# A change to a kernel

A Trainium2 kernel in raw Bass. Each change is traced through the code before it is run; then its result is given, and at the end why.

## The inputs

From the reference program:

~~~python
kernel_name = 'mk_gnn_ffn_d1_gnn_r32_81eb0f'
~~~

The reference program's inputs, by name, type and shape:

~~~text
x: float32 [3125, 256]
src: int32 [53125]
dst: int32 [53125]
edge_weight: float32 [53125]
L0_gnn_c1_w1: float32 [256, 256]
L0_gnn_c1_b1: float32 [256]
L0_gnn_c1_w2: float32 [256, 256]
L0_gnn_c1_b2: float32 [256]
L0_gnn_c1_g: float32 [256]
L0_gnn_c1_b: float32 [256]
L0_gnn_bn1_g: float32 [256]
L0_gnn_bn1_b: float32 [256]
L0_gnn_c2_w1: float32 [256, 256]
L0_gnn_c2_b1: float32 [256]
L0_gnn_c2_w2: float32 [256, 256]
L0_gnn_c2_b2: float32 [256]
L0_gnn_c2_g: float32 [256]
L0_gnn_c2_b: float32 [256]
L0_gnn_bn2_g: float32 [256]
L0_gnn_bn2_b: float32 [256]
L0_ffn_gate_w: float32 [256, 8]
L0_ffn_gate_b: float32 [8]
L0_ffn_w1: float32 [8, 256, 1024]
L0_ffn_b1: float32 [8, 1024]
L0_ffn_w2: float32 [8, 1024, 256]
L0_ffn_b2: float32 [8, 256]
~~~

## The kernel

This version passes the check below. Parts that the changes do not touch are left out, as marked.

~~~python
from contextlib import ExitStack
import numpy as np
import concourse.bass as bass
from concourse import mybir
F32 = mybir.dt.float32
I32 = mybir.dt.int32
U32 = mybir.dt.uint32
ALU = mybir.AluOpType
ACT = mybir.ActivationFunctionType
AX_X = mybir.AxisListType.X
P = 128
EPS = 1e-5
FLT_MAX = float(np.finfo(np.float32).max)
NAN_TO_NUM_INF = 1e4
def gnn_moe_program(nc, x, src, dst, ew, conv, gate_w, gate_b, w1, b1, w2, b2, out):
    N, D = x.shape
    (E,) = src.shape
    NE, _, F = w1.shape
    H = D // P
    TILES = -(-N // P)
    TAIL = N - (TILES - 1) * P
    NPAD = TILES * P
    CHUNKS = -(-E // P)
    GROUPS = -(-CHUNKS // P)
    CROSS = TILES - 1
    BLOCK = 8
    GROUP = 4
    BODY = 2 * BLOCK
    ITER = CHUNKS // BODY
    BLOCKS = CHUNKS // BLOCK
    NGROUP = CHUNKS // GROUP
    XGROUP = CROSS // GROUP
    assert CROSS <= 24 and 96 + CHUNKS <= 512
    assert CHUNKS % BODY == 0 and CROSS % GROUP == 0 and H == 2
    NB = -(-N // 512)
    EARLY = [-(-(CHUNKS * 512 * (j + 1) // N + 8 + GROUP) // BODY) for j in range(NB)]
    EARLY = [i for i in EARLY if i <= ITER - 3]
    FT = F // P
    CAP = max(1, -(-5 * N // (4 * NE)))
    ESLOT = 512
    ST = ESLOT // P
    ROW = 2 * D + 2
    FAR = 1 << 20
    assert CAP <= ESLOT
    XG = [(0, 4), (4, 10), (10, 16), (16, 22), (22, TILES)]
    h_dram = [nc.dram_tensor(f"h{l}", (N, D), F32, kind="Internal").ap() for l in range(2)]
    ebuf = nc.dram_tensor("expert_rows", (NE * ESLOT, ROW), F32, kind="Internal").ap()
    with ExitStack() as ctx:
        def sb(name, shape, dt=F32):
            return ctx.enter_context(nc.sbuf_tensor(name, shape, dt))
        def sem(name):
            return ctx.enter_context(nc.semaphore(name))
        rows = sb("rows", [P, TILES, ROW])
        xnT = sb("xnT", [P, H, NPAD])
        aggT = sb("aggT", [P, H, NPAD + P])
        zT = sb("zT", [P, H, NPAD])
        msgs = sb("msgs", [P, BODY, D])
        S = sb("S", [P, 2 * GROUP, P])
        edges = aggT[:, :, :].rearrange("p h n -> p (h n)")
        GE = GROUPS * P
        metaI = edges[:, 0:2 * GE].bitcast(I32).rearrange("p (k g e) -> p k g e", k=2, e=P)
        metaF = edges[:, 2 * GE:5 * GE].rearrange("p (k g e) -> p k g e", k=3, e=P)
        relT = edges[:, 5 * GE:6 * GE].rearrange("p (g e) -> p g e", e=P)
        metaE = sb("metaE", [P, 3, CHUNKS + BLOCK])
        metaX = sb("metaX", [P, 3, CROSS])
        idx_x = sb("idx_x", [P, CROSS], I32)
# ... lines 67 to 73 left out
        iota_f = sb("iota_f", [P, P])
        bound_i = sb("bound_i", [P, CROSS], I32)
        bound = sb("bound", [P, CROSS])
        gt_first, pick = (
            edges[:, 6 * GE + P + k * GROUPS * CROSS:6 * GE + P + (k + 1) * GROUPS * CROSS].rearrange("p (g u) -> p g u", g=GROUPS)
            for k in range(2))
        nfar = sb("nfar", [P, GROUPS])
        ident = sb("ident", [P, P])
        upper = sb("upper", [P, P])
        ones = sb("ones", [P, P])
        wc = sb("wc", [P, 2, 2, H, D])
        b1row = sb("b1row", [P, 2, D])
        colsrc = S[:, 2 * GROUP - 1, :]
        farW = edges[:, 7 * GE:8 * GE].rearrange("p (g e) -> p g e", e=P)
        far = edges[:, 8 * GE:9 * GE].rearrange("p (g e) -> p g e", e=P)
        cols = sb("cols", [P, P])
        gw = sb("gw", [P, H, NE])
        gb = sb("gb", [P, NE])
        we1 = sb("we1", [P, 2, H, F])
        we2 = sb("we2", [P, 2, FT, D])
        be2 = sb("be2", [P, 2, D])
        st = sb("st", [P, TILES, 6])
        mv = sb("mv", [P, TILES, 2])
# ... lines 97 to 106 left out
        bsc = sb("bsc", [P, H])
        bms = sb("bms", [P, H])
        bof = sb("bof", [P, H])
        lg, ex, hot, tot, cum = (
            xnT[:, 1, NPAD - (k + 1) * TILES * NE:NPAD - k * TILES * NE].rearrange("p (t e) -> p t e", e=NE) for k in range(5))
        rank_i = sb("rank_i", [P, NE], I32)
        rank = sb("rank", [P, NE])
        base_i = sb("base_i", [P, NE], I32)
# ... lines 115 to 119 left out
        tok_i = sb("tok_i", [P, TILES], I32)
        tok_f = sb("tok_f", [P, TILES])
        slot_i = sb("slot_i", [P, TILES], I32)
        xf, zf, af = (t[:, :, :].rearrange("p h n -> p (h n)") for t in (xnT, zT, aggT))
        hid = [b[:, 0:FT * ESLOT].rearrange("p (f s) -> p f s", f=FT) for b in (xf, zf)]
        inT = [b[:, FT * ESLOT:(FT + H) * ESLOT].rearrange("p (h s) -> p h s", h=H) for b in (xf, zf)]
        erow = [af[:, i * ST * ROW:(i + 1) * ST * ROW].rearrange("p (s r) -> p s r", s=ST) for i in range(2)]
        yv = af[:, 2 * ST * ROW:2 * ST * ROW + D]
        ymask = af[:, 2 * ST * ROW + D:2 * ST * ROW + 2 * D]
        ya = af[:, 2 * ST * ROW + 2 * D:2 * ST * ROW + 3 * D]
        yo = msgs[:, 0:4, :]
        fill = we1[:, 1, 0, 0:ROW]
        bank = [ctx.enter_context(nc.psum_tensor(f"bank{i}", [P, 512], F32)) for i in range(8)]
        x_in = [sem(f"x_in{g}") for g in range(len(XG))]
        meta_zero = sem("meta_zero")
# ... lines 135 to 161 left out
        pool_go = sem("pool_go")
# ... lines 163 to 186 left out
        slots_ready = sem("slots_ready")
        x1_stored = sem("x1_stored")
        dispatched = sem("dispatched")
        w_in = [sem(f"w_in{i}") for i in range(2)]
        erow_in = [sem(f"erow_in{i}") for i in range(2)]
        pe_in = sem("pe_in")
        in_out = sem("in_out")
        pe_hid = sem("pe_hid")
        hid_out = sem("hid_out")
        pe_y = sem("pe_y")
        y_read = sem("y_read")
        y_ready = sem("y_ready")
        y_sent = [sem(f"y_sent{i}") for i in range(4)]
        def expert_bias(e, f):
            return cols[:, e * FT + f:e * FT + f + 1]
        B2, G, B, BNG, BNB = range(5)
        VEC = NE * FT
        def vec(l, which, h=None):
            c = VEC + (l * 5 + which) * H
            return cols[:, c:c + H] if h is None else cols[:, c + h:c + h + 1]
        PAIRS = [(2 * j, min(2, TILES - 2 * j)) for j in range(-(-TILES // 2))]
        NP = len(PAIRS)
        EDGES_AT = 3
        WIDTH = [min(512, N - 512 * j) for j in range(NB)]
        ZEROED = 2 * GROUP
        ACC = ZEROED + CHUNKS
        T_BANKS = ((6, 7), (5, 6, 7))
        H_BANKS = (4, 5, 0, 1)
        BACK_BANKS = (0, 1, 3, 4)
        STORES = len(XG) + 1
        xt = x[0:(TILES - 1) * P, :].rearrange("(t p) d -> p t d", p=P)
        block = ctx.enter_context(nc.Block())
        @block.sync
        def _(sp):
            def load_x(g):
                a, b = XG[g]
                if b == TILES:
                    sp.wait_ge(tail_zero, 1)
                    sp.dma_start(rows[0:TAIL, TILES - 1, D:2 * D], x[(TILES - 1) * P:, :]).then_inc(x_in[g], 16)
                    b -= 1
                sp.dma_start(rows[:, a:b, D:2 * D], xt[:, a:b, :]).then_inc(x_in[g], 16)
            load_x(1)
            whole, rest = CHUNKS - 1 - (GROUPS - 1) * P, E - (CHUNKS - 1) * P
            sp.wait_ge(meta_zero, 4)
            for ap, to in ((src, metaI[:, 0]), (dst, metaI[:, 1]), (ew, metaF[:, 2])):
                g3, cut = (GROUPS - 1) * P * P, (CHUNKS - 1) * P
                sp.dma_start(to[:, 0:GROUPS - 1, :], ap[0:g3].rearrange("(g c e) -> c g e", c=P, e=P)).then_inc(meta_in, 16)
                sp.dma_start(to[0:whole, GROUPS - 1, :], ap[g3:cut].rearrange("(c e) -> c e", e=P)).then_inc(meta_in, 16)
                sp.dma_start(to[whole:whole + 1, GROUPS - 1, 0:rest], ap[cut:E].rearrange("(c e) -> c e", c=1)).then_inc(meta_in, 16)
            for g in range(2, len(XG)):
                load_x(g)
            def load_expert(e):
                sp.dma_start(we1[:, e % 2], w1[e].rearrange("(h p) f -> p h f", p=P)).then_inc(w_in[e % 2], 16)
                sp.dma_start(we2[:, e % 2], w2[e].rearrange("(f p) n -> p f n", p=P)).then_inc(w_in[e % 2], 16)
                sp.dma_start(be2[:, e % 2, :], b2[e:e + 1, :].partition_broadcast(P)).then_inc(w_in[e % 2], 16)
            for l in range(2):
                ht = h_dram[l][0:(TILES - 1) * P, :].rearrange("(t p) d -> p t d", p=P)
                for a, b in XG:
                    sp.wait_ge(h_out, l * NP + -(-b // 2))
                    if b == TILES:
                        b -= 1
                        sp.dma_start(h_dram[l][b * P:, :], rows[0:TAIL, b, 0:D]).then_inc(h_stored, 16)
                    sp.dma_start(ht[:, a:b, :], rows[:, a:b, 0:D]).then_inc(h_stored, 16)
                if l == 0:
                    load_expert(0)
                    sp.wait_ge(fill_ready, 2)
                    with sp.Fori(0, NE * ST, 1) as i:
                        sp.wait_ge(acc_done, i * BLOCK + (ZEROED + BLOCK))
                        sp.dma_start(ebuf[bass.ds(i * P, P), :], fill).then_inc(filled, 16)
                    sp.wait_ge(filled, 16 * NE * ST)
                    load_expert(1)
            ot = out[0:(TILES - 1) * P, :].rearrange("(t p) d -> p t d", p=P)
            for a, b in XG:
                sp.wait_ge(x1_ready, -(-b // 2))
                if b == TILES:
                    b -= 1
                    sp.dma_start(out[b * P:, :], rows[0:TAIL, b, D:2 * D]).then_inc(x1_stored, 16)
                sp.dma_start(ot[:, a:b, :], rows[:, a:b, D:2 * D]).then_inc(x1_stored, 16)
            sp.wait_ge(dispatched, 16 * TILES)
            for e in range(NE):
                if e >= 2:
                    sp.wait_ge(y_ready, ST * (e - 1))
                    for i in range(4):
                        sp.wait_ge(y_sent[i], 16 * (e - 1))
                sp.dma_start(erow[e % 2], ebuf[e * ESLOT:(e + 1) * ESLOT, :].rearrange("(s p) r -> p s r", p=P)).then_inc(erow_in[e % 2], 16)
                if e >= 2:
                    load_expert(e)
            for i in range(4):
                sp.wait_ge(y_sent[i], 16 * (NE * ST // 4))
        @block.gpsimd
        def _(pool):
            nc.gpsimd.memset(metaI[:, 0, GROUPS - 1, :], 0).then_inc(meta_zero, 1)
            nc.gpsimd.memset(metaI[:, 1, GROUPS - 1, :], NPAD + P).then_inc(meta_zero, 1)
            nc.gpsimd.memset(metaF[:, 2, GROUPS - 1, :], 0.0).then_inc(meta_zero, 1)
            nc.gpsimd.memset(colsrc, 0.0).then_inc(meta_zero, 1)
            nc.gpsimd.iota(iota_i[:, :], [[1, P]], base=0, channel_multiplier=0).then_inc(consts, 1)
            nc.gpsimd.iota(bound_i[:, :], [[P, CROSS]], base=P, channel_multiplier=0).then_inc(consts, 1)
            nc.gpsimd.iota(rank_i[:, :], [[-1, NE]], base=NE, channel_multiplier=0).then_inc(consts, 1)
            nc.gpsimd.iota(base_i[:, :], [[ESLOT, NE]], base=0, channel_multiplier=0).then_inc(consts, 1)
            nc.gpsimd.iota(tok_i[:, :], [[P, TILES]], base=0, channel_multiplier=1).then_inc(consts, 1)
            nc.gpsimd.memset(ident[:, :], 0.0).then_inc(consts, 1)
            nc.gpsimd.memset(upper[:, :], 1.0).then_inc(consts, 1)
            nc.gpsimd.memset(ones[:, :], 1.0).then_inc(consts, 1)
            pool.wait_ge(consts, 8)
            nc.gpsimd.affine_select(out=ident[:, :], in_=ident[:, :], compare_op=ALU.not_equal, fill=1.0, base=0,
# ... lines 292 to 312 left out
            for l in range(2):
# ... lines 314 to 331 left out
                with pool.If(late > 0):
                    pool.wait_ge(acc_done, (l + 1) * ACC)
                    for u in range(CROSS):
# ... lines 335 to 340 left out
                        if u % GROUP == GROUP - 1:
                            pool.wait_ge(x_got, 16 * (l * CROSS + u + 1))
            pool.wait_ge(filled, 16 * NE * ST)
            pool.wait_ge(slots_ready, 1)
            for t in range(TILES):
                nc.gpsimd.indirect_dma_start(
                    out=ebuf, out_offset=bass.IndirectOffsetOnAxis(ap=slot_i[:, t:t + 1], axis=0),
                    in_=rows[:, t, :], in_offset=None, bounds_check=NE * ESLOT - 1, oob_is_err=False,
                ).then_inc(dispatched, 16)
            pool.wait_ge(x1_stored, 16 * STORES)
            for i in range(NE * ST):
                e, s = divmod(i, ST)
                pool.wait_ge(y_ready, i + 1)
                nc.gpsimd.indirect_dma_start(
                    out=out, out_offset=bass.IndirectOffsetOnAxis(ap=erow[e % 2][:, s, 2 * D:2 * D + 1].bitcast(I32), axis=0),
                    in_=yo[:, i % 4, :], in_offset=None, bounds_check=N - 1, oob_is_err=False,
                ).then_inc(y_sent[i % 4], 16)
        @block.tensor
        def _(pe):
            pe.wait_ge(consts, 10)
            def rows_to_T(n, j):
                t, w = PAIRS[j]
                pe.wait_ge(rows_norm, n * TILES + t + w)
                B = T_BANKS[n]
                if j >= len(B):
                    pe.wait_ge(tr_out, n * NP + j + 1 - len(B))
                for h in range(H):
                    for k in range(w):
                        mm = nc.tensor.transpose(bank[B[j % len(B)]][:, h * 256 + k * P:h * 256 + (k + 1) * P],
                                                 rows[:, t + k, h * P:(h + 1) * P], ident[:, :])
                mm.then_inc(pe_tr, 1)
            def h_rows(l, j):
                t, w = PAIRS[j]
# ... lines 374 to 386 left out
            def z_blocks(first, end):
                for n in range(first * H, end * H):
                    j, fo = divmod(n, H)
                    if n >= 4:
                        pe.wait_ge(z_out, l * NB * H + n - 3)
                    for h in range(H):
                        mm = nc.tensor.matmul(bank[4 + n % 4][:, 0:WIDTH[j]], wc[:, l, 1, h, fo * P:(fo + 1) * P],
                                              aggT[:, h, 512 * j:512 * j + WIDTH[j]], start=(h == 0), stop=(h == H - 1))
                    mm.then_inc(pe_z, 1)
# ... lines 396 to 476 left out
            for j in range(NP + 2):
# ... lines 478 to 484 left out
                for k in range(w):
                    o = bank[2][:, (t + k) * NE:(t + k + 1) * NE]
                    for h in range(H):
                        mm = nc.tensor.matmul(o, aggT[:, h, (t + k) * P:(t + k + 1) * P], gw[:, h, :], start=(h == 0), stop=(h == H - 1))
            mm.then_inc(pe_gate, 1)
            pe.wait_ge(hot_ready, 1)
            hots = hot[:, :, :].rearrange("p t e -> p (t e)")
            nc.tensor.matmul(bank[3][:, 0:TILES * NE], upper[:, :], hots, start=True, stop=True)
            nc.tensor.matmul(bank[4][:, 0:TILES * NE], ones[:, :], hots, start=True, stop=True).then_inc(pe_rank, 1)
            def expert_in(e):
                pe.wait_ge(erow_in[e % 2], 16 * (e // 2 + 1))
                for h in range(H):
                    for s in range(ST):
                        mm = nc.tensor.transpose(bank[h][:, s * P:(s + 1) * P], erow[e % 2][:, s, h * P:(h + 1) * P], ident[:, :])
                mm.then_inc(pe_in, 1)
            expert_in(0)
            for e in range(NE):
                pe.wait_ge(in_out, e + 1)
                pe.wait_ge(w_in[e % 2], 48 * (e // 2 + 1))
                for f in range(FT):
                    n = e * FT + f
                    if n >= 3:
                        pe.wait_ge(hid_out, n - 2)
                    for h in range(H):
                        mm = nc.tensor.matmul(bank[2 + n % 3][:, 0:CAP], we1[:, e % 2, h, f * P:(f + 1) * P], inT[e % 2][:, h, 0:CAP],
                                              start=(h == 0), stop=(h == H - 1))
                    mm.then_inc(pe_hid, 1)
                if e + 1 < NE:
                    expert_in(e + 1)
                pe.wait_ge(hid_out, (e + 1) * FT)
                for s in range(ST):
                    n = e * ST + s
                    if n >= 3:
                        pe.wait_ge(y_read, n - 2)
                    o = bank[5 + n % 3][:, 0:D]
                    for f in range(FT):
                        mm = nc.tensor.matmul(o, hid[e % 2][:, f, s * P:(s + 1) * P], we2[:, e % 2, f, :], start=(f == 0), stop=(f == FT - 1))
                    mm.then_inc(pe_y, 1)
        @block.scalar
        def _(act):
            def layernorm_sqrt(n, g):
                a, b = XG[g]
                act.wait_ge(var_ready, n * len(XG) + g + 1)
                nc.scalar.activation(sq[:, a:b], sd[:, a:b], ACT.Sqrt).then_inc(sqrt_done, 1)
            def T_out(n, to, j):
                t, w = PAIRS[j]
                act.wait_ge(pe_tr, n * NP + j + 1)
                nc.scalar.copy(to[:, :, t * P:(t + w) * P],
                               bank[T_BANKS[n][j % len(T_BANKS[n])]][:, :].rearrange("p (h n) -> p h n", h=H)[:, :, 0:w * P]).then_inc(tr_out, 1)
            def h_rows_out(l, j):
                t, w = PAIRS[j]
                act.wait_ge(h_sum, l * NP + j + 1)
                nc.scalar.activation(rows[:, t:t + w, 0:D], rows[:, t:t + w, 0:D], ACT.Relu).then_inc(h_out, 1)
            def z_out_blocks(first, end):
                for n in range(first * H, end * H):
                    j, fo = divmod(n, H)
                    act.wait_ge(pe_z, l * NB * H + n + 1)
                    nc.scalar.activation(zT[:, fo, 512 * j:512 * j + WIDTH[j]], bank[4 + n % 4][:, 0:WIDTH[j]], ACT.Identity,
                                         bias=vec(l, B2, fo)).then_inc(z_out, 1)
# ... lines 544 to 557 left out
            def stage(b, c0):
                nc.scalar.copy(idx_now[:, b, :], metaE[:, 0, bass.ds(c0, BLOCK)])
                nc.scalar.copy(relw_now[:, b, :, :], metaE[:, 1:3, bass.ds(c0, BLOCK)]).then_inc(staged, 1)
# ... lines 561 to 585 left out
            for l in range(2):
# ... lines 587 to 606 left out
                for k in range(2):
# ... lines 608 to 610 left out
                    for n in range(NB * H):
                        j, fo = divmod(n, H)
                        a = zT[:, fo, 512 * j:512 * j + WIDTH[j]]
                        if k == 0:
                            nc.scalar.activation(a, a, ACT.Relu, bias=bof[:, fo:fo + 1], scale=bsc[:, fo:fo + 1]).then_inc(y_out, 1)
                        elif l == 0:
                            nc.scalar.activation(a, a, ACT.Relu, bias=bof[:, fo:fo + 1], scale=bsc[:, fo:fo + 1]).then_inc(act_in, 1)
                        else:
                            act.wait_ge(res_mul, n + 1)
                            nc.scalar.activation(a, a, ACT.Relu, bias=bof[:, fo:fo + 1]).then_inc(act_in, 1)
            act.wait_ge(h_stored, 16 * STORES * 2)
            norm_pairs(1, lambda j: T_out(1, aggT, j - 2) if j >= 2 else None)
            for j in range(NP - 2, NP):
                T_out(1, aggT, j)
            act.wait_ge(lg_ready, 1)
            nc.scalar.activation(ex[:, :, :], lg[:, :, :], ACT.Exp).then_inc(exp_done, 1)
            for e in range(NE):
                act.wait_ge(pe_in, e + 1)
                if e >= 2:
                    act.wait_ge(pe_y, ST * (e - 1))
                for h in range(H):
                    c = nc.scalar.copy(inT[e % 2][:, h, :], bank[h][:, :])
                c.then_inc(in_out, 1)
                for f in range(FT):
                    n = e * FT + f
                    act.wait_ge(pe_hid, n + 1)
                    nc.scalar.activation(hid[e % 2][:, f, 0:CAP], bank[2 + n % 3][:, 0:CAP], ACT.Relu,
                                         bias=expert_bias(e, f)).then_inc(hid_out, 1)
        @block.vector
        def _(dve):
            chain = [0]
            def then(ins):
                chain[0] += 1
                ins.then_inc(dve_chain, 1)
                dve.wait_ge(dve_chain, chain[0])
            def layernorm(n, g, arrived):
                a, b = XG[g]
                for t in range(a, b):
                    arrived(t)
                    c = nc.vector.bn_stats(st[:, t, :], rows[:, t, D:2 * D])
                then(c)
                for t in range(a, b):
                    c = nc.vector.bn_aggr(mv[:, t, :], st[:, t, :])
                then(c)
                nc.vector.tensor_scalar(sd[:, a:b], mv[:, a:b, 1], EPS, None, ALU.add).then_inc(var_ready, 1)
            def layernorm_coef(n, g):
                a, b = XG[g]
                dve.wait_ge(sqrt_done, n * len(XG) + g + 1)
                then(nc.vector.reciprocal(rs[:, a:b], sq[:, a:b]))
                nc.vector.scalar_tensor_tensor(out=nmr[:, a:b], in0=mv[:, a:b, 0], scalar=-1.0, in1=rs[:, a:b],
                                               op0=ALU.mult, op1=ALU.mult).then_inc(norm_coef, 1)
            def h_plus_bias(l, j):
                t, w = PAIRS[j]
                dve.wait_ge(pe_h, l * NP + j + 1)
                nc.vector.tensor_tensor(rows[:, t:t + w, 0:D], bank[H_BANKS[j % 4]][:, 0:w * D].rearrange("p (t d) -> p t d", t=w),
                                        b1row[:, l:l + 1, :].broadcast_to([P, w, D]), ALU.add).then_inc(h_sum, 1)
# ... lines 667 to 688 left out
            def edges_placed():
                dve.wait_ge(pe_meta, 1)
                nc.vector.tensor_copy(idx_x[:, :], bank[3][:, 0:CROSS])
                nc.vector.tensor_tensor(metaX[:, 1, :], bank[3][:, 32:32 + CROSS], bound[:, :], ALU.subtract)
                nc.vector.tensor_copy(metaX[:, 2, :], bank[3][:, 64:64 + CROSS])
                nc.vector.tensor_copy(late_f[:, NB:], bank[3][0:1, 24:25])
                nc.vector.tensor_copy(offs[:, :], bank[3][0:1, 96:96 + CHUNKS])
                nc.vector.tensor_copy(offs_f[:, :], bank[3][0:1, 96:96 + CHUNKS]).then_inc(metaE_done, 1)
            def x_arrived(t):
                g = next(g for g, (a, b) in enumerate(XG) if a <= t < b)
                if XG[g][0] == t:
                    dve.wait_ge(x_in[g], 32 if XG[g][1] == TILES else 16)
# ... lines 701 to 724 left out
            def build_S(half, q):
                b, c0 = (q // 2) % 2, (q % 2) * GROUP
                for k in range(GROUP):
                    c = nc.vector.tensor_scalar(S[:, half * GROUP + k, :], iota_f[:, :], relw_now[:, b, 0, c0 + k:c0 + k + 1],
                                                relw_now[:, b, 1, c0 + k:c0 + k + 1], ALU.is_equal, ALU.mult)
                c.then_inc(s_ready, 1)
            def stats(n):
                j, fo = divmod(n, H)
                return nc.vector.bn_stats(bst[:, fo, j, :], zT[:, fo, 512 * j:512 * j + WIDTH[j]])
            def z_stats(n):
                dve.wait_ge(z_out, l * NB * H + n + 1)
                return stats(n)
# ... lines 737 to 819 left out
            L = bank[2][:, 0:TILES * NE].rearrange("p (t e) -> p t e", e=NE)
            def wide(a):
                return a[:, :].rearrange("p (t o) -> p t o", o=1).broadcast_to([P, TILES, NE])
            def each(a):
                return a[:, :].rearrange("p (o e) -> p o e", o=1).broadcast_to([P, TILES, NE])
# ... lines 825 to 855 left out
            nc.vector.tensor_scalar(r3[:, :], r3[:, :], -float(FAR), float(FAR), ALU.mult, ALU.add)
            then(nc.vector.tensor_tensor(r2[:, :], r2[:, :], r4[:, :], ALU.add))
            nc.vector.tensor_tensor(slot_i[:, :], r2[:, :], r3[:, :], ALU.add).then_inc(slots_ready, 1)
            for i in range(NE * ST):
                e, s = divmod(i, ST)
                er = erow[e % 2]
                dve.wait_ge(pe_y, i + 1)
                nc.vector.tensor_tensor(yv, bank[5 + i % 3][:, 0:D], be2[:, e % 2, :], ALU.add).then_inc(y_read, 1)
                dve.wait_ge(y_read, i + 1)
                then(nc.vector.tensor_scalar(yv, yv, er[:, s, 2 * D + 1:2 * D + 2], None, ALU.mult))
                nc.vector.tensor_tensor(ymask, yv, yv, ALU.subtract)
                nc.vector.tensor_scalar(ya, yv, FLT_MAX, NAN_TO_NUM_INF, ALU.is_gt, ALU.mult)
                if i >= 4:
                    dve.wait_ge(y_sent[i % 4], 16 * (i // 4))
                then(nc.vector.tensor_scalar(yo[:, i % 4, :], yv, -FLT_MAX, -NAN_TO_NUM_INF, ALU.is_lt, ALU.mult))
                then(nc.vector.tensor_tensor(ya, ya, yo[:, i % 4, :], ALU.add))
                then(nc.vector.copy_predicated(yv, ymask.bitcast(U32), ya))
                nc.vector.tensor_tensor(yo[:, i % 4, :], yv, er[:, s, D:2 * D], ALU.add).then_inc(y_ready, 1)
                dve.wait_ge(y_ready, i + 1)
_INS = ["x", "src", "dst", "edge_weight"] + [f"L0_gnn_{k}" for k in (
    "c1_w1", "c1_b1", "c1_w2", "c1_b2", "c1_g", "c1_b", "bn1_g", "bn1_b",
    "c2_w1", "c2_b1", "c2_w2", "c2_b2", "c2_g", "c2_b", "bn2_g", "bn2_b")] + [
    f"L0_ffn_{k}" for k in ("gate_w", "gate_b", "w1", "b1", "w2", "b2")]
def build(nc, ap, out):
    conv = []
    for l in (1, 2):
        c = {k: ap[f"L0_gnn_c{l}_{k}"] for k in ("w1", "b1", "w2", "b2", "g", "b")}
        c["bng"], c["bnb"] = ap[f"L0_gnn_bn{l}_g"], ap[f"L0_gnn_bn{l}_b"]
        conv.append(c)
    f = {k: ap[f"L0_ffn_{k}"] for k in ("gate_w", "gate_b", "w1", "b1", "w2", "b2")}
    gnn_moe_program(nc, ap["x"], ap["src"], ap["dst"], ap["edge_weight"], conv, f["gate_w"], f["gate_b"],
                    f["w1"], f["b1"], f["w2"], f["b2"], out)
def kernel(**inputs):
# ... lines 889 to 893 left out
    for name in _INS:
        a = _np.ascontiguousarray(inputs[name])
        arrays[f"in_{name}"] = a
        aps[name] = nc.dram_tensor(f"in_{name}", a.shape, mybir.dt.from_np(a.dtype), kind="ExternalInput").ap()
    out = nc.dram_tensor("out_x", arrays["in_x"].shape, F32, kind="ExternalOutput").ap()
# ... lines 899 to 902 left out
~~~

## The check

Each version is built for the chip and then run in the instruction-level simulator with its race detector on. The run must end, and the outputs must be finite and agree with the reference within bounds. A version can fail by a data race, a semaphore race, a deadlock, NaN or inf, wrong values, a read of memory that it has not written, or a refusal by the build. The simulator fills memory that was never written with NaN and refuses most reads of bytes that still belong to an earlier tile. The race detector takes semaphore waits and drains, with what follows from them, as order. Queue order serves between TensorE's matmuls and transposes, except in the row-tile case below; on another engine it does not order a compute instruction's write after an earlier compute instruction's read, whatever the distance. It also counts as data races, when nothing orders them, two engines on one PSUM bank and 32-partition quadrant, reads included; two matmuls from different row tiles of one tiling mode into one bank and quadrant; and two Pool instructions in which different Q7 cores both read or both write the same 16 partitions, the cores being counted from each operand's start partition. A wait on an engine's compute instruction covers its earlier compute instructions. Most reads of SBUF or PSUM bytes last written under another tensor's name are refused, padding included.

## Change 1, to the kernel above

~~~diff
--- before.py
+++ after.py
@@ -3,6 +3,7 @@
 import concourse.bass as bass
 from concourse import mybir
 F32 = mybir.dt.float32
+F32R = mybir.dt.float32r
 I32 = mybir.dt.int32
 U32 = mybir.dt.uint32
 ALU = mybir.AluOpType
@@ -37,11 +38,12 @@
     EARLY = [i for i in EARLY if i <= ITER - 3]
     FT = F // P
     CAP = max(1, -(-5 * N // (4 * NE)))
+    USED = CAP + CAP % 2
     ESLOT = 512
     ST = ESLOT // P
     ROW = 2 * D + 2
     FAR = 1 << 20
-    assert CAP <= ESLOT
+    assert CAP <= ESLOT and ST == 4 and NE % 2 == 0 and NE >= 6
     XG = [(0, 4), (4, 10), (10, 16), (16, 22), (22, TILES)]
     h_dram = [nc.dram_tensor(f"h{l}", (N, D), F32, kind="Internal").ap() for l in range(2)]
     ebuf = nc.dram_tensor("expert_rows", (NE * ESLOT, ROW), F32, kind="Internal").ap()
@@ -51,16 +53,8 @@
         def sem(name):
             return ctx.enter_context(nc.semaphore(name))
         rows = sb("rows", [P, TILES, ROW])
-        xnT = sb("xnT", [P, H, NPAD])
-        aggT = sb("aggT", [P, H, NPAD + P])
-        zT = sb("zT", [P, H, NPAD])
         msgs = sb("msgs", [P, BODY, D])
         S = sb("S", [P, 2 * GROUP, P])
-        edges = aggT[:, :, :].rearrange("p h n -> p (h n)")
-        GE = GROUPS * P
-        metaI = edges[:, 0:2 * GE].bitcast(I32).rearrange("p (k g e) -> p k g e", k=2, e=P)
-        metaF = edges[:, 2 * GE:5 * GE].rearrange("p (k g e) -> p k g e", k=3, e=P)
-        relT = edges[:, 5 * GE:6 * GE].rearrange("p (g e) -> p g e", e=P)
         metaE = sb("metaE", [P, 3, CHUNKS + BLOCK])
         metaX = sb("metaX", [P, 3, CROSS])
         idx_x = sb("idx_x", [P, CROSS], I32)
@@ -74,9 +68,6 @@
         iota_f = sb("iota_f", [P, P])
         bound_i = sb("bound_i", [P, CROSS], I32)
         bound = sb("bound", [P, CROSS])
-        gt_first, pick = (
-            edges[:, 6 * GE + P + k * GROUPS * CROSS:6 * GE + P + (k + 1) * GROUPS * CROSS].rearrange("p (g u) -> p g u", g=GROUPS)
-            for k in range(2))
         nfar = sb("nfar", [P, GROUPS])
         ident = sb("ident", [P, P])
         upper = sb("upper", [P, P])
@@ -84,13 +75,11 @@
         wc = sb("wc", [P, 2, 2, H, D])
         b1row = sb("b1row", [P, 2, D])
         colsrc = S[:, 2 * GROUP - 1, :]
-        farW = edges[:, 7 * GE:8 * GE].rearrange("p (g e) -> p g e", e=P)
-        far = edges[:, 8 * GE:9 * GE].rearrange("p (g e) -> p g e", e=P)
         cols = sb("cols", [P, P])
         gw = sb("gw", [P, H, NE])
         gb = sb("gb", [P, NE])
-        we1 = sb("we1", [P, 2, H, F])
-        we2 = sb("we2", [P, 2, FT, D])
+        we1 = sb("we1", [P, H, F])
+        we2 = sb("we2", [P, FT, D])
         be2 = sb("be2", [P, 2, D])
         st = sb("st", [P, TILES, 6])
         mv = sb("mv", [P, TILES, 2])
@@ -107,8 +96,6 @@
         bsc = sb("bsc", [P, H])
         bms = sb("bms", [P, H])
         bof = sb("bof", [P, H])
-        lg, ex, hot, tot, cum = (
-            xnT[:, 1, NPAD - (k + 1) * TILES * NE:NPAD - k * TILES * NE].rearrange("p (t e) -> p t e", e=NE) for k in range(5))
         rank_i = sb("rank_i", [P, NE], I32)
         rank = sb("rank", [P, NE])
         base_i = sb("base_i", [P, NE], I32)
@@ -120,15 +107,35 @@
         tok_i = sb("tok_i", [P, TILES], I32)
         tok_f = sb("tok_f", [P, TILES])
         slot_i = sb("slot_i", [P, TILES], I32)
-        xf, zf, af = (t[:, :, :].rearrange("p h n -> p (h n)") for t in (xnT, zT, aggT))
-        hid = [b[:, 0:FT * ESLOT].rearrange("p (f s) -> p f s", f=FT) for b in (xf, zf)]
-        inT = [b[:, FT * ESLOT:(FT + H) * ESLOT].rearrange("p (h s) -> p h s", h=H) for b in (xf, zf)]
-        erow = [af[:, i * ST * ROW:(i + 1) * ST * ROW].rearrange("p (s r) -> p s r", s=ST) for i in range(2)]
-        yv = af[:, 2 * ST * ROW:2 * ST * ROW + D]
-        ymask = af[:, 2 * ST * ROW + D:2 * ST * ROW + 2 * D]
-        ya = af[:, 2 * ST * ROW + 2 * D:2 * ST * ROW + 3 * D]
-        yo = msgs[:, 0:4, :]
-        fill = we1[:, 1, 0, 0:ROW]
+        with ExitStack() as gnn:
+            xnT = gnn.enter_context(nc.sbuf_tensor("xnT", [P, H, NPAD], F32))
+            aggT = gnn.enter_context(nc.sbuf_tensor("aggT", [P, H, NPAD + P], F32))
+            zT = gnn.enter_context(nc.sbuf_tensor("zT", [P, H, NPAD], F32))
+        w1h, w1l = (sb(name, [P, H, F], F32R) for name in ("w1h", "w1l"))
+        w2h, w2l = (sb(name, [P, FT, D], F32R) for name in ("w2h", "w2l"))
+        hidh, hidl = (sb(name, [P, FT, ESLOT], F32R) for name in ("hidh", "hidl"))
+        inh, inl = (sb(name, [P, H, USED], F32R) for name in ("inh", "inl"))
+        edges = aggT[:, :, :].rearrange("p h n -> p (h n)")
+        GE = GROUPS * P
+        metaI = edges[:, 0:2 * GE].bitcast(I32).rearrange("p (k g e) -> p k g e", k=2, e=P)
+        metaF = edges[:, 2 * GE:5 * GE].rearrange("p (k g e) -> p k g e", k=3, e=P)
+        relT = edges[:, 5 * GE:6 * GE].rearrange("p (g e) -> p g e", e=P)
+        gt_first, pick = (
+            edges[:, 6 * GE + P + k * GROUPS * CROSS:6 * GE + P + (k + 1) * GROUPS * CROSS].rearrange("p (g u) -> p g u", g=GROUPS)
+            for k in range(2))
+        farW = edges[:, 7 * GE:8 * GE].rearrange("p (g e) -> p g e", e=P)
+        far = edges[:, 8 * GE:9 * GE].rearrange("p (g e) -> p g e", e=P)
+        lg, ex, hot, tot, cum = (
+            xnT[:, 1, NPAD - (k + 1) * TILES * NE:NPAD - k * TILES * NE].rearrange("p (t e) -> p t e", e=NE) for k in range(5))
+        flat = rows[:, :, :].rearrange("p t r -> p (t r)")
+        REST = ROW - D
+        erow, erest = ([flat[:, a + i * ST * w:a + (i + 1) * ST * w].rearrange("p (s r) -> p s r", s=ST) for i in range(2)]
+                       for a, w in ((0, D), (2 * ST * D, REST)))
+        yv, ymask, ya = (flat[:, 2 * ST * ROW + i * 2 * D:2 * ST * ROW + (i + 1) * 2 * D].rearrange("p (s d) -> p s d", s=2)
+                         for i in range(3))
+        yo = msgs[:, 0:ST, :]
+        hidf = msgs[:, ST:, :].rearrange("p j d -> p (j d)")[:, 0:4 * USED].rearrange("p (i s) -> p i s", i=4)
+        fill = we1[:, 0, 0:ROW]
         bank = [ctx.enter_context(nc.psum_tensor(f"bank{i}", [P, 512], F32)) for i in range(8)]
         x_in = [sem(f"x_in{g}") for g in range(len(XG))]
         meta_zero = sem("meta_zero")
@@ -187,18 +194,33 @@
         slots_ready = sem("slots_ready")
         x1_stored = sem("x1_stored")
         dispatched = sem("dispatched")
-        w_in = [sem(f"w_in{i}") for i in range(2)]
+        w1_raw = sem("w1_raw")
+        w2_raw = sem("w2_raw")
+        be2_in = [sem(f"be2_in{i}") for i in range(2)]
         erow_in = [sem(f"erow_in{i}") for i in range(2)]
+        erest_in = [sem(f"erest_in{i}") for i in range(2)]
+        w1h_done = sem("w1h_done")
+        w1l_done = sem("w1l_done")
+        w2h_done = sem("w2h_done")
+        w2l_done = sem("w2l_done")
+        pads_done = sem("pads_done")
         pe_in = sem("pe_in")
-        in_out = sem("in_out")
+        inh_done = sem("inh_done")
+        inl_done = sem("inl_done")
         pe_hid = sem("pe_hid")
-        hid_out = sem("hid_out")
+        hidf_done = sem("hidf_done")
+        hidh_done = sem("hidh_done")
+        hidl_done = sem("hidl_done")
         pe_y = sem("pe_y")
         y_read = sem("y_read")
+        dve_go = sem("dve_go")
+        yv_done = sem("yv_done")
+        y_step = sem("y_step")
+        mask_done = sem("mask_done")
         y_ready = sem("y_ready")
-        y_sent = [sem(f"y_sent{i}") for i in range(4)]
-        def expert_bias(e, f):
-            return cols[:, e * FT + f:e * FT + f + 1]
+        y_sent = [sem(f"y_sent{i}") for i in range(ST)]
+        def expert_bias(i, k, f):
+            return cols[:, bass.ds(i * (2 * FT) + (k * FT + f), 1)]
         B2, G, B, BNG, BNB = range(5)
         VEC = NE * FT
         def vec(l, which, h=None):
@@ -215,6 +237,17 @@
         BACK_BANKS = (0, 1, 3, 4)
         STORES = len(XG) + 1
         xt = x[0:(TILES - 1) * P, :].rearrange("(t p) d -> p t d", p=P)
+        w1v = w1.rearrange("e (h p) f -> p (e h) f", p=P)
+        w2v = w2.rearrange("e (f p) n -> p (e f) n", p=P)
+        ebv = ebuf.rearrange("(t p) r -> p t r", p=P)
+        def experts(eng, one):
+            one(0, 0, True, False)
+            one(0, 1, False, False)
+            with eng.Fori(1, NE // 2 - 1, 1) as i:
+                for k in range(2):
+                    one(i, k, False, False)
+            one(NE // 2 - 1, 0, False, False)
+            one(NE // 2 - 1, 1, False, True)
         block = ctx.enter_context(nc.Block())
         @block.sync
         def _(sp):
@@ -235,10 +268,6 @@
                 sp.dma_start(to[whole:whole + 1, GROUPS - 1, 0:rest], ap[cut:E].rearrange("(c e) -> c e", c=1)).then_inc(meta_in, 16)
             for g in range(2, len(XG)):
                 load_x(g)
-            def load_expert(e):
-                sp.dma_start(we1[:, e % 2], w1[e].rearrange("(h p) f -> p h f", p=P)).then_inc(w_in[e % 2], 16)
-                sp.dma_start(we2[:, e % 2], w2[e].rearrange("(f p) n -> p f n", p=P)).then_inc(w_in[e % 2], 16)
-                sp.dma_start(be2[:, e % 2, :], b2[e:e + 1, :].partition_broadcast(P)).then_inc(w_in[e % 2], 16)
             for l in range(2):
                 ht = h_dram[l][0:(TILES - 1) * P, :].rearrange("(t p) d -> p t d", p=P)
                 for a, b in XG:
@@ -248,13 +277,14 @@
                         sp.dma_start(h_dram[l][b * P:, :], rows[0:TAIL, b, 0:D]).then_inc(h_stored, 16)
                     sp.dma_start(ht[:, a:b, :], rows[:, a:b, 0:D]).then_inc(h_stored, 16)
                 if l == 0:
-                    load_expert(0)
                     sp.wait_ge(fill_ready, 2)
                     with sp.Fori(0, NE * ST, 1) as i:
                         sp.wait_ge(acc_done, i * BLOCK + (ZEROED + BLOCK))
                         sp.dma_start(ebuf[bass.ds(i * P, P), :], fill).then_inc(filled, 16)
                     sp.wait_ge(filled, 16 * NE * ST)
-                    load_expert(1)
+                    sp.dma_start(we1[:, :, :], w1v[:, 0:H, :]).then_inc(w1_raw, 16)
+                    sp.dma_start(we2[:, :, :], w2v[:, 0:FT, :]).then_inc(w2_raw, 16)
+                    sp.dma_start(be2[:, 0, :], b2[0:1, :].partition_broadcast(P)).then_inc(be2_in[0], 16)
             ot = out[0:(TILES - 1) * P, :].rearrange("(t p) d -> p t d", p=P)
             for a, b in XG:
                 sp.wait_ge(x1_ready, -(-b // 2))
@@ -263,16 +293,27 @@
                     sp.dma_start(out[b * P:, :], rows[0:TAIL, b, D:2 * D]).then_inc(x1_stored, 16)
                 sp.dma_start(ot[:, a:b, :], rows[:, a:b, D:2 * D]).then_inc(x1_stored, 16)
             sp.wait_ge(dispatched, 16 * TILES)
-            for e in range(NE):
-                if e >= 2:
-                    sp.wait_ge(y_ready, ST * (e - 1))
-                    for i in range(4):
-                        sp.wait_ge(y_sent[i], 16 * (e - 1))
-                sp.dma_start(erow[e % 2], ebuf[e * ESLOT:(e + 1) * ESLOT, :].rearrange("(s p) r -> p s r", p=P)).then_inc(erow_in[e % 2], 16)
-                if e >= 2:
-                    load_expert(e)
-            for i in range(4):
-                sp.wait_ge(y_sent[i], 16 * (NE * ST // 4))
+            sp.wait_ge(x1_stored, 16 * STORES)
+            sp.dma_start(erow[0], ebv[:, 0:ST, 0:D]).then_inc(erow_in[0], 16)
+            sp.dma_start(erest[0], ebv[:, 0:ST, D:]).then_inc(erest_in[0], 16)
+            def next_expert(i, k, first, last):
+                if last:
+                    return
+                if not first:
+                    sp.wait_ge(pe_in, i * 2 + k)
+                sp.dma_start(erow[1 - k], ebv[:, bass.ds(i * (2 * ST) + (k + 1) * ST, ST), 0:D]).then_inc(erow_in[1 - k], 16)
+                sp.wait_ge(w1l_done, i * 2 + (k + 1))
+                sp.dma_start(we1[:, :, :], w1v[:, bass.ds(i * (2 * H) + (k + 1) * H, H), :]).then_inc(w1_raw, 16)
+                if not first:
+                    for s in range(ST):
+                        sp.wait_ge(y_sent[s], i * 32 + 16 * k)
+                sp.dma_start(erest[1 - k], ebv[:, bass.ds(i * (2 * ST) + (k + 1) * ST, ST), D:]).then_inc(erest_in[1 - k], 16)
+                sp.dma_start(be2[:, 1 - k, :], b2[bass.ds(i * 2 + (k + 1), 1), :].partition_broadcast(P)).then_inc(be2_in[1 - k], 16)
+                sp.wait_ge(w2l_done, i * 2 + (k + 1))
+                sp.dma_start(we2[:, :, :], w2v[:, bass.ds(i * (2 * FT) + (k + 1) * FT, FT), :]).then_inc(w2_raw, 16)
+            experts(sp, next_expert)
+            for s in range(ST):
+                sp.wait_ge(y_sent[s], 16 * NE)
         @block.gpsimd
         def _(pool):
             nc.gpsimd.memset(metaI[:, 0, GROUPS - 1, :], 0).then_inc(meta_zero, 1)
@@ -348,13 +389,24 @@
                     in_=rows[:, t, :], in_offset=None, bounds_check=NE * ESLOT - 1, oob_is_err=False,
                 ).then_inc(dispatched, 16)
             pool.wait_ge(x1_stored, 16 * STORES)
-            for i in range(NE * ST):
-                e, s = divmod(i, ST)
-                pool.wait_ge(y_ready, i + 1)
-                nc.gpsimd.indirect_dma_start(
-                    out=out, out_offset=bass.IndirectOffsetOnAxis(ap=erow[e % 2][:, s, 2 * D:2 * D + 1].bitcast(I32), axis=0),
-                    in_=yo[:, i % 4, :], in_offset=None, bounds_check=N - 1, oob_is_err=False,
-                ).then_inc(y_sent[i % 4], 16)
+            def lows_and_rows(i, k, first, last):
+                if not last:
+                    pool.wait_ge(w1h_done, i * 2 + (k + 2))
+                    nc.gpsimd.tensor_tensor(w1l[:, :, :], we1[:, :, :], w1h[:, :, :].bitcast(F32), ALU.subtract).then_inc(w1l_done, 1)
+                for p in range(2):
+                    pool.wait_ge(yv_done, i * 4 + (2 * k + p + 1))
+                    nc.gpsimd.tensor_tensor(ymask, yv, yv, ALU.subtract).then_inc(mask_done, 1)
+                    if p and not last:
+                        pool.wait_ge(w2h_done, i * 2 + (k + 2))
+                        nc.gpsimd.tensor_tensor(w2l[:, :, :], we2[:, :, :], w2h[:, :, :].bitcast(F32), ALU.subtract).then_inc(w2l_done, 1)
+                    pool.wait_ge(y_ready, i * 4 + (2 * k + p + 1))
+                    pool.sem_inc(pool_go, 1)
+                    for s in range(2 * p, 2 * p + 2):
+                        nc.gpsimd.indirect_dma_start(
+                            out=out, out_offset=bass.IndirectOffsetOnAxis(ap=erest[k][:, s, D:D + 1].bitcast(I32), axis=0),
+                            in_=yo[:, s, :], in_offset=None, bounds_check=N - 1, oob_is_err=False,
+                        ).then_inc(y_sent[s], 16)
+            experts(pool, lows_and_rows)
         @block.tensor
         def _(pe):
             pe.wait_ge(consts, 10)
@@ -491,35 +543,44 @@
             hots = hot[:, :, :].rearrange("p t e -> p (t e)")
             nc.tensor.matmul(bank[3][:, 0:TILES * NE], upper[:, :], hots, start=True, stop=True)
             nc.tensor.matmul(bank[4][:, 0:TILES * NE], ones[:, :], hots, start=True, stop=True).then_inc(pe_rank, 1)
-            def expert_in(e):
-                pe.wait_ge(erow_in[e % 2], 16 * (e // 2 + 1))
+            def expert_in(k, loads):
+                pe.wait_ge(erow_in[k], loads)
                 for h in range(H):
                     for s in range(ST):
-                        mm = nc.tensor.transpose(bank[h][:, s * P:(s + 1) * P], erow[e % 2][:, s, h * P:(h + 1) * P], ident[:, :])
+                        mm = nc.tensor.transpose(bank[h][:, s * P:(s + 1) * P], erow[k][:, s, h * P:(h + 1) * P], ident[:, :])
                 mm.then_inc(pe_in, 1)
-            expert_in(0)
-            for e in range(NE):
-                pe.wait_ge(in_out, e + 1)
-                pe.wait_ge(w_in[e % 2], 48 * (e // 2 + 1))
+            def expert(i, k, first, last):
+                pe.wait_ge(inl_done, i * (2 * H) + (k + 1) * H)
+                pe.wait_ge(w1l_done, i * 2 + (k + 1))
                 for f in range(FT):
-                    n = e * FT + f
-                    if n >= 3:
-                        pe.wait_ge(hid_out, n - 2)
+                    if not first or f >= 4:
+                        pe.wait_ge(hidf_done, i * (2 * FT) + (k * FT + f - 3))
+                    n = 0
                     for h in range(H):
-                        mm = nc.tensor.matmul(bank[2 + n % 3][:, 0:CAP], we1[:, e % 2, h, f * P:(f + 1) * P], inT[e % 2][:, h, 0:CAP],
-                                              start=(h == 0), stop=(h == H - 1))
+                        for a, b in ((w1h, inh), (w1l, inh), (w1h, inl)):
+                            mm = nc.tensor.matmul(bank[2 + f % 4][:, 0:USED], a[:, h, f * P:(f + 1) * P], b[:, h, :],
+                                                  start=(n == 0), stop=(n == 3 * H - 1))
+                            n += 1
                     mm.then_inc(pe_hid, 1)
-                if e + 1 < NE:
-                    expert_in(e + 1)
-                pe.wait_ge(hid_out, (e + 1) * FT)
+                if not last:
+                    expert_in(1 - k, i * 16 + 16 * (k + 1))
+                pe.wait_ge(w2l_done, i * 2 + (k + 1))
                 for s in range(ST):
-                    n = e * ST + s
-                    if n >= 3:
-                        pe.wait_ge(y_read, n - 2)
-                    o = bank[5 + n % 3][:, 0:D]
+                    if s % 2 == 0 and not first:
+                        pe.wait_ge(y_read, i * 4 + (2 * k + s // 2 - 1))
+                    n = 0
                     for f in range(FT):
-                        mm = nc.tensor.matmul(o, hid[e % 2][:, f, s * P:(s + 1) * P], we2[:, e % 2, f, :], start=(f == 0), stop=(f == FT - 1))
-                    mm.then_inc(pe_y, 1)
+                        if s == 0:
+                            pe.wait_ge(hidl_done, i * (2 * FT) + (k * FT + f + 1))
+                        for a, b in ((hidh, w2h), (hidl, w2h), (hidh, w2l)):
+                            mm = nc.tensor.matmul(bank[6 + s // 2][:, (s % 2) * D:(s % 2 + 1) * D], a[:, f, s * P:(s + 1) * P], b[:, f, :],
+                                                  start=(n == 0), stop=(n == 3 * FT - 1))
+                            n += 1
+                    if s % 2:
+                        mm.then_inc(pe_y, 1)
+            expert_in(0, 16)
+            pe.wait_ge(pads_done, 2 * FT)
+            experts(pe, expert)
         @block.scalar
         def _(act):
             def layernorm_sqrt(n, g):
@@ -624,18 +685,34 @@
                 T_out(1, aggT, j)
             act.wait_ge(lg_ready, 1)
             nc.scalar.activation(ex[:, :, :], lg[:, :, :], ACT.Exp).then_inc(exp_done, 1)
-            for e in range(NE):
-                act.wait_ge(pe_in, e + 1)
-                if e >= 2:
-                    act.wait_ge(pe_y, ST * (e - 1))
+            act.wait_ge(slots_ready, 1)
+            act.wait_ge(w1_raw, 16)
+            nc.scalar.copy(w1h[:, :, :], we1[:, :, :]).then_inc(w1h_done, 1)
+            act.wait_ge(w2_raw, 16)
+            nc.scalar.copy(w2h[:, :, :], we2[:, :, :]).then_inc(w2h_done, 1)
+            def in_high(count):
+                act.wait_ge(pe_in, count)
                 for h in range(H):
-                    c = nc.scalar.copy(inT[e % 2][:, h, :], bank[h][:, :])
-                c.then_inc(in_out, 1)
+                    nc.scalar.copy(inh[:, h, :], bank[h][:, 0:USED]).then_inc(inh_done, 1)
+            in_high(1)
+            def highs(i, k, first, last):
+                if not first:
+                    act.wait_ge(w2_raw, i * 32 + 16 * (k + 1))
+                    act.wait_ge(pe_y, i * 4 + 2 * k)
+                    nc.scalar.copy(w2h[:, :, :], we2[:, :, :]).then_inc(w2h_done, 1)
                 for f in range(FT):
-                    n = e * FT + f
-                    act.wait_ge(pe_hid, n + 1)
-                    nc.scalar.activation(hid[e % 2][:, f, 0:CAP], bank[2 + n % 3][:, 0:CAP], ACT.Relu,
-                                         bias=expert_bias(e, f)).then_inc(hid_out, 1)
+                    act.wait_ge(pe_hid, i * (2 * FT) + (k * FT + f + 1))
+                    if not first or f >= 4:
+                        act.wait_ge(hidl_done, i * (2 * FT) + (k * FT + f - 3))
+                    nc.scalar.activation(hidf[:, f % 4, :], bank[2 + f % 4][:, 0:USED], ACT.Relu,
+                                         bias=expert_bias(i, k, f)).then_inc(hidf_done, 1)
+                    act.wait_ge(hidf_done, i * (2 * FT) + (k * FT + f + 1))
+                    nc.scalar.copy(hidh[:, f, 0:USED], hidf[:, f % 4, :]).then_inc(hidh_done, 1)
+                if not last:
+                    act.wait_ge(w1_raw, i * 32 + 16 * (k + 2))
+                    nc.scalar.copy(w1h[:, :, :], we1[:, :, :]).then_inc(w1h_done, 1)
+                    in_high(i * 2 + (k + 2))
+            experts(act, highs)
         @block.vector
         def _(dve):
             chain = [0]
@@ -856,22 +933,62 @@
             nc.vector.tensor_scalar(r3[:, :], r3[:, :], -float(FAR), float(FAR), ALU.mult, ALU.add)
             then(nc.vector.tensor_tensor(r2[:, :], r2[:, :], r4[:, :], ALU.add))
             nc.vector.tensor_tensor(slot_i[:, :], r2[:, :], r3[:, :], ALU.add).then_inc(slots_ready, 1)
-            for i in range(NE * ST):
-                e, s = divmod(i, ST)
-                er = erow[e % 2]
-                dve.wait_ge(pe_y, i + 1)
-                nc.vector.tensor_tensor(yv, bank[5 + i % 3][:, 0:D], be2[:, e % 2, :], ALU.add).then_inc(y_read, 1)
-                dve.wait_ge(y_read, i + 1)
-                then(nc.vector.tensor_scalar(yv, yv, er[:, s, 2 * D + 1:2 * D + 2], None, ALU.mult))
-                nc.vector.tensor_tensor(ymask, yv, yv, ALU.subtract)
+            for part in (hidh, hidl):
+                for f in range(FT):
+                    nc.vector.tensor_scalar(part[:, f, USED:], iota_f[:, 0:ESLOT - USED], 0.0, None, ALU.mult).then_inc(pads_done, 1)
+            dve.wait_ge(w1h_done, 1)
+            nc.vector.tensor_tensor(w1l[:, :, :], we1[:, :, :], w1h[:, :, :].bitcast(F32), ALU.subtract).then_inc(w1l_done, 1)
+            dve.wait_ge(w2h_done, 1)
+            nc.vector.tensor_tensor(w2l[:, :, :], we2[:, :, :], w2h[:, :, :].bitcast(F32), ALU.subtract).then_inc(w2l_done, 1)
+            def in_low(count):
+                for h in range(H):
+                    dve.wait_ge(inh_done, count - H + h + 1)
+                    nc.vector.tensor_tensor(inl[:, h, :], bank[h][:, 0:USED], inh[:, h, :].bitcast(F32), ALU.subtract).then_inc(inl_done, 1)
+            def y_pair(i, k, first, p):
+                er, m = erest[k], 2 * k + p + 1
+                dve.wait_ge(pe_y, i * 4 + m)
+                if p == 0:
+                    dve.wait_ge(be2_in[k], i * 16 + 16)
+                    dve.wait_ge(erest_in[k], i * 16 + 16)
+                nc.vector.tensor_tensor(yv, bank[6 + p][:, :].rearrange("p (s d) -> p s d", s=2),
+                                        be2[:, k:k + 1, :].broadcast_to([P, 2, D]), ALU.add).then_inc(y_read, 1)
+                dve.wait_ge(y_read, i * 4 + m)
+                for s in range(2):
+                    c = nc.vector.tensor_scalar(yv[:, s, :], yv[:, s, :], er[:, 2 * p + s, D + 1:D + 2], None, ALU.mult)
+                c.then_inc(yv_done, 1)
+                dve.wait_ge(yv_done, i * 4 + m)
                 nc.vector.tensor_scalar(ya, yv, FLT_MAX, NAN_TO_NUM_INF, ALU.is_gt, ALU.mult)
-                if i >= 4:
-                    dve.wait_ge(y_sent[i % 4], 16 * (i // 4))
-                then(nc.vector.tensor_scalar(yo[:, i % 4, :], yv, -FLT_MAX, -NAN_TO_NUM_INF, ALU.is_lt, ALU.mult))
-                then(nc.vector.tensor_tensor(ya, ya, yo[:, i % 4, :], ALU.add))
-                then(nc.vector.copy_predicated(yv, ymask.bitcast(U32), ya))
-                nc.vector.tensor_tensor(yo[:, i % 4, :], yv, er[:, s, D:2 * D], ALU.add).then_inc(y_ready, 1)
-                dve.wait_ge(y_ready, i + 1)
+                if not first:
+                    for s in range(2 * p, 2 * p + 2):
+                        dve.wait_ge(y_sent[s], i * 32 + 16 * k)
+                to = yo[:, 2 * p:2 * p + 2, :]
+                nc.vector.tensor_scalar(to, yv, -FLT_MAX, -NAN_TO_NUM_INF, ALU.is_lt, ALU.mult).then_inc(y_step, 1)
+                dve.wait_ge(y_step, i * 12 + (3 * m - 2))
+                nc.vector.tensor_tensor(ya, ya, to, ALU.add).then_inc(y_step, 1)
+                dve.wait_ge(y_step, i * 12 + (3 * m - 1))
+                dve.wait_ge(mask_done, i * 4 + m)
+                dve.sem_inc(dve_go, 1)
+                nc.vector.copy_predicated(yv, ymask.bitcast(U32), ya).then_inc(y_step, 1)
+                dve.wait_ge(y_step, i * 12 + 3 * m)
+                nc.vector.tensor_tensor(to, yv, er[:, 2 * p:2 * p + 2, 0:D], ALU.add).then_inc(y_ready, 1)
+                dve.wait_ge(y_ready, i * 4 + m)
+            in_low(H)
+            def lows_and_y(i, k, first, last):
+                if not first:
+                    if k:
+                        y_pair(i, 0, isinstance(i, int) and i == 0, 1)
+                    else:
+                        y_pair(i - 1, 1, False, 1)
+                for f in range(FT):
+                    dve.wait_ge(hidh_done, i * (2 * FT) + (k * FT + f + 1))
+                    nc.vector.tensor_tensor(hidl[:, f, 0:USED], hidf[:, f % 4, :], hidh[:, f, 0:USED].bitcast(F32),
+                                            ALU.subtract).then_inc(hidl_done, 1)
+                if not last:
+                    in_low(i * (2 * H) + (k + 2) * H)
+                y_pair(i, k, first, 0)
+                if last:
+                    y_pair(i, k, False, 1)
+            experts(dve, lows_and_y)
 _INS = ["x", "src", "dst", "edge_weight"] + [f"L0_gnn_{k}" for k in (
     "c1_w1", "c1_b1", "c1_w2", "c1_b2", "c1_g", "c1_b", "bn1_g", "bn1_b",
     "c2_w1", "c2_b1", "c2_w2", "c2_b2", "c2_g", "c2_b", "bn2_g", "bn2_b")] + [
~~~

### Trace

**Step 1. The hunks in order.**
- `F32R` and `USED` are added, and the assert now wants `ST == 4` and `NE` even and at least 6.
- `xnT`, `aggT` and `zT` move into an inner `ExitStack` that closes. `w1h, w1l, w2h, w2l, hidh, hidl, inh, inl` are then allocated. `we1` and `we2` become single buffers.
- `erow`, `erest`, `yv`, `ymask` and `ya` move into `rows`. `hidf` and `yo` lie in `msgs`. `fill` is `we1[:, 0, 0:ROW]`.
- New semaphores replace `w_in`, `in_out` and `hid_out`. `experts` peels expert 0, expert 1 and the last two, and loops over the rest.
- SP: loads for one expert ahead. Pool: low halves, mask, scatter. PE: three products per term, hidden in banks 2-5, y in banks 6-7. ACT: high halves and Relu. DVE: pads, low halves, y pairs.

**Step 2. Shapes and space.** `(22, TILES)`, `CROSS <= 24` and `CROSS % 4 == 0` give TILES = 25, so NPAD = 3200. The old three tensors take 25600 + 26624 + 25600 = 77824 bytes. `ROW` = 514 must fit in `F`, and the old `hid` views hold FT + 2 to at most 12; the natural FT is 8. The new set is 4·8192 + 2·16384 + two of at most 4096, at most 73728 bytes, under 77824. `we1` and `we2` shrink. Space closes. `iota_f[:, 0:ESLOT - USED]` needs a width of at most 128: with NE = 8, `CAP` is 481 to 500, so it is 12 to 30.

**Step 3. Do the new tensors overwrite live GNN bytes?** ACT's first write follows `act.wait_ge(slots_ready, 1)`. That increment comes on DVE after `then(... r2 ... r4 ...)`, and DVE earlier consumed `pe_gate`, `exp_done` and `pe_rank` results, so PE's reads of `aggT` and `hot` and ACT's read of `lg` precede it. DVE writes the pads itself; queue order would not protect its own earlier reads of `hot` or `cum`, but that last `then` waits on an instruction that covers all of them. Only the `slot_i` add follows, and it reads `r2` and `r3`. Closed.

**Step 4. First writer of every new name.** `w1h` and `w2h`: ACT copies; `w1l` and `w2l`: DVE for expert 0, Pool afterwards. `inh` and `inl` are written over all `USED` columns from banks 0 and 1, each fully transposed. `hidh` and `hidl`: columns from `USED` by `pads_done`, the rest per f; PE has `pe.wait_ge(pads_done, 2 * FT)`. No column of a stationary slice is left unwritten.

**Step 5. `rows` reused.** `erow` occupies 0..2048, `erest` 2048..4112, `yv` starts at 2·4·514 = 4112 and `ya` ends at 5648, below 12850. SP waits `dispatched` for all tiles and `x1_stored` before the first load, so the scatter and store reads are finished. `erest` columns: x at 0..256, index at D, gate at D + 1, the old 2D and 2D + 1 less D. `fill`: `filled` is awaited in full before `we1` is loaded.

**Step 6. SP counts.** Write e = 2i + k. `next_expert` waits `pe_in` ≥ e, so expert e-1's transposes have left `erow[1-k]`. `w1l_done` ≥ e+1 frees `we1`: the low subtraction follows ACT's copy. `y_sent` ≥ 16e frees `erest[1-k]` and `be2[1-k]`, since expert e-1's y additions precede its scatters. For e = 1: 16 per slot, as i·32 + 16k gives. For e = NE-1 it returns. Each load semaphore has one load in flight: the next is issued only after a chain through the earlier wait.

**Step 7. PE counts.** `expert_in(1 - k, i*16 + 16*(k+1))`: e = 0 waits 16 on buffer 1, e = 1 waits 32 on buffer 0 (its second load), e = 2 waits 32 on buffer 1. Correct. Hidden bank `2 + f % 4` waits `hidf_done` ≥ e·FT + f - 3, the Relu of four earlier; this holds across experts with FT a multiple of 4. Banks 0 and 1 are rewritten only after `inl_done` ≥ (e+1)H, which also covers ACT's reads. Bank 6 waits `y_read` ≥ 2e-1, bank 7 ≥ 2e: the preceding expert's pairs.

**Step 8. Two y groups in one bank.** s = 0 and s = 1 fill halves of bank 6, each with `start`. The second start clears bits over the bank, not data, as the Trainium skill's "PSUM — Partial Sum Buffer" states; the first group is complete by then. DVE reads only after `pe_y` at odd s. ACT and DVE never share a bank: DVE reads bank h after `inh_done`, while ACT is on the other bank.

**Step 9. Overwriting the split weights.** `w1h` of e+1 follows `pe_hid` through (e+1)FT, so PE has finished `w1h` and `w1l` of e; PE itself had waited `w1l_done`, so the subtractor has finished reading. `w2h` waits `pe_y` ≥ 2e. `inh` waits `pe_in` e+2, issued after the hidden matmuls of e. `hidf` slot reuse waits `hidl_done` four back. `hidh` of e is written after the same `pe_y`. All closed.

**Step 10. Do two engines incrementing `w1l_done` race?** DVE gives 1. Pool gives 2 only after `w1h_done` ≥ 2, hence after `pe_hid` of expert 0, hence after PE's wait on 1. `w2l_done` likewise goes through `pe_y` ≥ 2. Ordered. `dve_go` has no printed waiter; the later `pool_go` increments have no printed waiter either.

**Step 11. y on DVE and Pool.** `y_step` per pair: 3m-2, 3m-1, 3m plus 12i, matching three increments. Pool's mask reads `yv` after `yv_done`; DVE's `copy_predicated` waits `mask_done`, so no write meets that read. The next mask follows `yv_done`, which follows the awaited `y_ready`. For expert 0's second pair, `isinstance(i, int) and i == 0` skips the `y_sent` wait; the loop's i = 1, k = 0 takes `y_pair(0, 1, ...)` with 16. The last trip runs both pairs. Pool touches SBUF only.

**Step 12. Is there a cycle?** Pool at expert e wants `w1h` of e+1: ACT wants `w1_raw` from SP's trip e, which first needs trip e-1 complete: `y_sent` of experts up to e-2 and `w2l` of e-1. Both come from Pool's trip e-2, already finished. DVE's `in_low` for e+1 needs the same ACT copy, not Pool's current trip. Pool's `w2l` of e+1 between mask and scatter needs `w2h`, thus SP's `y_sent` up to e-1 and `pe_y` 2(e+1): both already available. DVE's own y_ready does not wait on that `w2l`. No cycle.

**Step 13. Legality and values.** Moving widths `USED` and D are even and at most 512. The rounded copies are read back through `bitcast(F32)`, and high·high + low·high + high·low loses only the low·low term, which is tiny. Omitted edge and norm helpers do not decide any of this.

**Step 14. Forecast.** No fault was found. The riskiest access is writing the new tensors over the closed GNN bytes; `act.wait_ge(slots_ready, 1)` and DVE's last `then` close it. Remaining doubt is the builder's view of float32r and of closed tensors. A pass is expected.

Verdict before the run: it passes the check (chance of passing: 77 in 100).

### Result

The version passed the check.

## Why change 1 passed

A near version was refused by the build:

~~~text
AssertionError: memset: ap has dtype dt.float32r, which MEMSET cannot write (the compiler back end fails NEFF generation with NCC_IXCG864, an ISA check); memset a float32 bitcast of the access pattern instead, ap.bitcast(dt.float32), which fills it with the constant's float32 bits (a float32r matmul truncates the low 12 mantissa bits of whatever the tile holds)
  line 1003, in kernel: build(nc, aps, out)
  line 990, in build: gnn_moe_program(nc, ap["x"], ap["src"], ap["dst"], ap["edge_weight"], conv, f["gate_w"], f["gate_b"],
  line 706, in gnn_moe_program: @block.vector
  line 926, in _: nc.vector.memset(hidh[:, :, CAP:], 0.0).then_inc(pads_done, 1)
~~~

From that version to this one (the hunks that bear on the fault; 13 others are left out):

~~~diff
--- before.py
+++ after.py
@@ -570,5 +580,5 @@
                         mm.then_inc(pe_y, 1)
             expert_in(0, 16)
-            pe.wait_ge(pads_done, 2)
+            pe.wait_ge(pads_done, 2 * FT)
             experts(pe, expert)
         @block.scalar
@@ -924,6 +934,7 @@
             then(nc.vector.tensor_tensor(r2[:, :], r2[:, :], r4[:, :], ALU.add))
             nc.vector.tensor_tensor(slot_i[:, :], r2[:, :], r3[:, :], ALU.add).then_inc(slots_ready, 1)
-            nc.vector.memset(hidh[:, :, CAP:], 0.0).then_inc(pads_done, 1)
-            nc.vector.memset(hidl[:, :, CAP:], 0.0).then_inc(pads_done, 1)
+            for part in (hidh, hidl):
+                for f in range(FT):
+                    nc.vector.tensor_scalar(part[:, f, USED:], iota_f[:, 0:ESLOT - USED], 0.0, None, ALU.mult).then_inc(pads_done, 1)
             dve.wait_ge(w1h_done, 1)
             nc.vector.tensor_tensor(w1l[:, :, :], we1[:, :, :], w1h[:, :, :].bitcast(F32), ALU.subtract).then_inc(w1l_done, 1)
~~~

The place where this could most easily have broken is the padding of `hidh` and `hidl`. PE reads full 128-column slices, `a[:, f, s * P:(s + 1) * P]`, while Relu's results reach only column `USED`, so something must write the rest in a float32r tensor.

The near version used `nc.vector.memset(hidh[:, :, CAP:], 0.0)`. The build stopped there: `memset: ap has dtype dt.float32r, which MEMSET cannot write`. That rule comes from the message, which says the compiler back end also fails NEFF generation.

The passing version writes `nc.vector.tensor_scalar(part[:, f, USED:], iota_f[:, 0:ESLOT - USED], 0.0, None, ALU.mult)`: a finite input times zero, by an instruction that the build accepted with a float32r output. It runs once per `part` and `f`, 2·FT increments, and `pe.wait_ge(pads_done, 2 * FT)` replaces the wait for 2. PE therefore reads neither unwritten columns nor half-padded tensors.

The printed hunks also start the pads at `USED` instead of `CAP`, and 13 other hunks are left out. The message is about none of these; whether each was needed is not run.

On a chip. No chip run of this version is shown, and a pass in the simulator leaves that open.

The trace in hindsight. Steps 6, 7, 9 and 11 carry the ordering, and their counts recompute. Step 4 gave the pads their writer and wait, but did not test whether a float32r output is legal for it; step 13 checked widths and bitcasts, not that write. The point that decided the near version stayed inside step 14's doubt about float32r. The pass settles that doubt, and the one about closed tensors, for the builder and simulator only.

Step 3 leaned on left-out DVE lines for the `pe_gate`, `exp_done` and `pe_rank` waits. Step 2 took FT = 8 and NE = 8 as likely values; step 7 needs FT to be a multiple of 4.

To carry over. When a change gives tensors the float32r type, check every instruction that writes them, padding fills included: memset is refused when its access pattern has dtype float32r, and the message offers `ap.bitcast(dt.float32)` instead. When one fill becomes several instructions, recount the wait that covers them.
